# Hidden-activation transposes in the feed-forward phase moved from the tensor engine to DMA transposes on the sync queue

A Trainium2 kernel in raw Bass, reviewed for correctness before it was run.

## The reference

~~~python
import numpy as np
import jax
import jax.numpy as jnp
def _softmax(x, axis=-1):
    return jax.nn.softmax(x, axis=axis)
def _gelu(x):
    return jax.nn.gelu(x, approximate=True)
def _silu(x):
    return jax.nn.silu(x)
def _sigmoid(x):
    return jax.nn.sigmoid(x)
def _layernorm(x, axis=-1, eps=1e-05):
    m = jnp.mean(x, axis=axis, keepdims=True)
    v = jnp.var(x, axis=axis, keepdims=True)
    return (x - m) / jnp.sqrt(v + eps)
def _scatter_add(tgt, idx, src, axis=0):
    return tgt.at[idx].add(src)
def _segment_sum(src, seg, n):
    return jax.ops.segment_sum(src, seg, n)
kernel_name = 'mk_decoder_postln_d1_seqx_r8_4bc967'
def setup_inputs(seed: int=0):
    np.random.seed(seed)
    _w = jnp.asarray
    def _rec_inputs():
        import jax
        import jax.numpy as jnp
        _rk = jax.random.key(seed)
        x = -0.0003929 + 0.9999 * jax.random.normal(jax.random.fold_in(_rk, 1), (32, 64, 512), jnp.float32)
        _lenS = 64 - jax.random.randint(jax.random.fold_in(_rk, 7), (32,), 0, max(1, 64 // 4) + 1, jnp.int32)
        _lenS2 = 64 - jax.random.randint(jax.random.fold_in(_rk, 8), (32,), 0, max(1, 64 // 4) + 1, jnp.int32)
        _ctx_4096P = jax.random.normal(jax.random.fold_in(_rk, 11), (32, 16, 512), jnp.float32)
        _ctx_4096c = jax.random.dirichlet(jax.random.fold_in(_rk, 511), 0.3 * jnp.ones((16,), jnp.float32), (32, 64))
        _ctx_4096t = jnp.einsum('bsk,bkd->bsd', _ctx_4096c, _ctx_4096P)
        _ctx_4096t = _ctx_4096t * jax.lax.rsqrt(jnp.mean(jnp.square(_ctx_4096t)) + 1e-12) * 0.953939
        ctx_4096 = 2.81802e-05 + 1.00001 * (_ctx_4096t + 0.3 * jax.random.normal(jax.random.fold_in(_rk, 611), (32, 64, 512), jnp.float32))
        return (x, ctx_4096)
    x, ctx_4096 = _rec_inputs()
    def _L0_attn_setup():
        import jax, jax.numpy as jnp
        import numpy as np
        B, C, L = (64, 64, 512)
        key = jax.random.key(seed)
        x = jax.random.normal(key, (B, C, L), dtype=jnp.float32)
        return {'x': x}
    _L0_attn_all = _L0_attn_setup()
    _L0_attn_in = {k: v for k, v in _L0_attn_all.items() if k in ()}
    del _L0_attn_all
    def _L0_xattn_setup():
        import jax, jax.numpy as jnp
        import numpy as np
        DIM = 64
        HEADS = 8
        DIM_HEAD = 64
        HIDDEN = HEADS * DIM_HEAD
        SCALE = DIM_HEAD ** (-0.5)
        key = jax.random.key(seed)
        ks = jax.random.split(key, 9)
        b, n = (8, 512)
        std = 1.0 / np.sqrt(DIM)
        return {'q': jax.random.normal(ks[0], (b, DIM, n), jnp.float32), 'k': jax.random.normal(ks[1], (b, DIM, n), jnp.float32), 'v': jax.random.normal(ks[2], (b, DIM, n), jnp.float32), 'Wq': jax.random.normal(ks[3], (HIDDEN, DIM), jnp.float32) * std, 'Wk': jax.random.normal(ks[4], (HIDDEN, DIM), jnp.float32) * std, 'Wv': jax.random.normal(ks[5], (HIDDEN, DIM), jnp.float32) * std, 'Wo': jax.random.normal(ks[6], (DIM, HIDDEN), jnp.float32) * (1.0 / np.sqrt(HIDDEN)), 'bo': jax.random.normal(ks[7], (DIM,), jnp.float32) * 0.01, 'g': jnp.ones((1, DIM, 1), jnp.float32)}
    _L0_xattn_all = _L0_xattn_setup()
    _L0_xattn_in = {k: v for k, v in _L0_xattn_all.items() if k in ('Wq', 'Wk', 'Wv', 'Wo', 'bo', 'g')}
    del _L0_xattn_all
    def _L0_ffn_setup():
        import jax, jax.numpy as jnp
        import numpy as np
        S_BITS = 3
        E_BITS = 4
        GROUP = 32
        HID = 512
        FFN = 1376
        B, S = (4, 256)
        def mx_qdq(x, s_bits=S_BITS, e_bits=E_BITS, group=GROUP):
            bias = 2 ** (e_bits - 1) - 1
            shp = x.shape
            xg = x.reshape(*shp[:-1], shp[-1] // group, group)
            tiny = jnp.float32(1e-30)
            amax = jnp.max(jnp.abs(xg), axis=-1, keepdims=True)
            shared_exp = jnp.floor(jnp.log2(jnp.maximum(amax, tiny))) - bias
            scale = jnp.exp2(shared_exp)
            xs = xg / scale
            p = jnp.clip(jnp.floor(jnp.log2(jnp.maximum(jnp.abs(xs), tiny))), 1 - bias, bias)
            step = jnp.exp2(p - s_bits)
            q = jnp.round(xs / step) * step
            maxval = jnp.exp2(jnp.float32(bias)) * (2.0 - 2.0 ** (-s_bits))
            q = jnp.clip(q, -maxval, maxval)
            dq = (q * scale).reshape(shp)
            return x + jax.lax.stop_gradient(dq - x)
        def mx_linear(x, w):
            return jnp.einsum('bsh,oh->bso', mx_qdq(x), mx_qdq(w))
        key = jax.random.key(seed)
        k1, k2, k3, k4 = jax.random.split(key, 4)
        return {'x': jax.random.normal(k1, (B, S, HID), dtype=jnp.float32), 'w_gate': jax.random.normal(k2, (FFN, HID), dtype=jnp.float32) * 0.02, 'w_up': jax.random.normal(k3, (FFN, HID), dtype=jnp.float32) * 0.02, 'w_down': jax.random.normal(k4, (HID, FFN), dtype=jnp.float32) * 0.02}
    _L0_ffn_all = _L0_ffn_setup()
    _L0_ffn_in = {k: v for k, v in _L0_ffn_all.items() if k in ('w_gate', 'w_up', 'w_down')}
    del _L0_ffn_all
    return {'x': x, 'ctx_4096': ctx_4096, 'L0_xattn_Wq': _L0_xattn_in['Wq'], 'L0_xattn_Wk': _L0_xattn_in['Wk'], 'L0_xattn_Wv': _L0_xattn_in['Wv'], 'L0_xattn_Wo': _L0_xattn_in['Wo'], 'L0_xattn_bo': _L0_xattn_in['bo'], 'L0_xattn_g': _L0_xattn_in['g'], 'L0_ffn_w_gate': _L0_ffn_in['w_gate'], 'L0_ffn_w_up': _L0_ffn_in['w_up'], 'L0_ffn_w_down': _L0_ffn_in['w_down']}
def reference(x, ctx_4096, L0_xattn_Wq, L0_xattn_Wk, L0_xattn_Wv, L0_xattn_Wo, L0_xattn_bo, L0_xattn_g, L0_ffn_w_gate, L0_ffn_w_up, L0_ffn_w_down):
    import jax
    import jax.numpy as jnp
    def _L0_attn_ref(x):
        import jax, jax.numpy as jnp
        import numpy as np
        B, C, L = (64, 64, 512)
        b, c, l = x.shape
        q = jnp.transpose(x, (2, 0, 1))
        scale = jnp.asarray(c, x.dtype) ** 0.5
        scores = jnp.einsum('lnc,lmc->lnm', q, q) / scale
        prob = jax.nn.softmax(scores, axis=-1)
        msg = jnp.einsum('lnm,lmc->lnc', prob, q)
        return x + jnp.transpose(msg, (1, 2, 0))
    def _L0_xattn_ref(q, k, v, Wq, Wk, Wv, Wo, bo, g):
        import jax, jax.numpy as jnp
        import numpy as np
        DIM = 64
        HEADS = 8
        DIM_HEAD = 64
        HIDDEN = HEADS * DIM_HEAD
        SCALE = DIM_HEAD ** (-0.5)
        b = q.shape[0]
        qh = jnp.einsum('bcn,oc->bon', q, Wq).reshape(b, HEADS, DIM_HEAD, -1)
        kh = jnp.einsum('bcn,oc->bon', k, Wk).reshape(b, HEADS, DIM_HEAD, -1)
        vh = jnp.einsum('bcn,oc->bon', v, Wv).reshape(b, HEADS, DIM_HEAD, -1)
        qh = jax.nn.softmax(qh, axis=-2) * SCALE
        kh = jax.nn.softmax(kh, axis=-1)
        context = jnp.einsum('bhdn,bhen->bhde', kh, vh)
        out = jnp.einsum('bhde,bhdn->bhen', context, qh)
        out = out.reshape(b, HIDDEN, -1)
        out = jnp.einsum('bcn,oc->bon', out, Wo) + bo[None, :, None]
        norm = jnp.maximum(jnp.sqrt(jnp.sum(out * out, axis=1, keepdims=True)), 1e-12)
        return out / norm * g * np.sqrt(DIM)
    def _L0_ffn_ref(x, w_gate, w_up, w_down):
        import jax, jax.numpy as jnp
        import numpy as np
        S_BITS = 3
        E_BITS = 4
        GROUP = 32
        HID = 512
        FFN = 1376
        B, S = (4, 256)
        def mx_qdq(x, s_bits=S_BITS, e_bits=E_BITS, group=GROUP):
            bias = 2 ** (e_bits - 1) - 1
            shp = x.shape
            xg = x.reshape(*shp[:-1], shp[-1] // group, group)
            tiny = jnp.float32(1e-30)
            amax = jnp.max(jnp.abs(xg), axis=-1, keepdims=True)
            shared_exp = jnp.floor(jnp.log2(jnp.maximum(amax, tiny))) - bias
            scale = jnp.exp2(shared_exp)
            xs = xg / scale
            p = jnp.clip(jnp.floor(jnp.log2(jnp.maximum(jnp.abs(xs), tiny))), 1 - bias, bias)
            step = jnp.exp2(p - s_bits)
            q = jnp.round(xs / step) * step
            maxval = jnp.exp2(jnp.float32(bias)) * (2.0 - 2.0 ** (-s_bits))
            q = jnp.clip(q, -maxval, maxval)
            dq = (q * scale).reshape(shp)
            return x + jax.lax.stop_gradient(dq - x)
        def mx_linear(x, w):
            return jnp.einsum('bsh,oh->bso', mx_qdq(x), mx_qdq(w))
        g = mx_linear(x, w_gate)
        u = mx_linear(x, w_up)
        return mx_linear(jax.nn.silu(g) * u, w_down)
    x = _layernorm(x + _L0_attn_ref(x), axis=-1)
    x = _layernorm(x + _L0_xattn_ref(x, ctx_4096, ctx_4096, L0_xattn_Wq, L0_xattn_Wk, L0_xattn_Wv, L0_xattn_Wo, L0_xattn_bo, L0_xattn_g), axis=-1)
    x = _layernorm(x + _L0_ffn_ref(x, L0_ffn_w_gate, L0_ffn_w_up, L0_ffn_w_down), axis=-1)
    return x
_drawn_inputs = setup_inputs
def setup_inputs(seed=0):
    import zlib
    import numpy as np
    out = dict(_drawn_inputs(seed))
    spreads = {'L0_xattn_g': (1.0, 0.2)}
    factors = {}
    for name, (base, spread) in spreads.items():
        noise = np.random.default_rng([zlib.crc32(name.encode()), seed]).standard_normal(out[name].shape)
        drawn = base * np.exp(spread * noise) if base else spread * noise
        out[name] = jnp.asarray(drawn.astype(out[name].dtype))
    for name, factor in factors.items():
        out[name] = (out[name] * factor).astype(out[name].dtype)
    return out
~~~

## The kernel before

This version passed the check below.

Parts that the change does not touch are left out, as marked.

~~~python
import itertools
import math
from contextlib import ExitStack
import concourse.bass as bass
from concourse import mybir
from concourse.bass import ds
ALU = mybir.AluOpType
ACT = mybir.ActivationFunctionType
F32 = mybir.dt.float32
BF16 = mybir.dt.bfloat16
FP16 = mybir.dt.float16
FP8 = mybir.dt.float8e4
I32 = mybir.dt.int32
X = mybir.AxisListType.X
XY = mybir.AxisListType.XY
P = 128
class Chain:
    def __init__(self, eng, sem):
        self.eng, self.sem, self.count = eng, sem, 0
    def link(self, ins):
        self.count = self.count + 1
        ins.then_inc(self.sem, 1)
# ... lines 23 to 25 left out
def decoder_kernel(nc, x, ctx_in, Wq, Wk, Wv, Wo, bo, g, w_gate, w_up, w_down, out):
    B, C, L = x.shape
    HID, DIM = Wq.shape
    DH = DIM
    HEADS = HID // DH
    FFN = w_gate.shape[0]
    GRP = 32
    T = B * C // P
    NJ = HID // P
    NT = L // P
    KT = L // P
    FT = (FFN + P - 1) // P
    FR = FFN - (FT - 1) * P
    GX, GH = L // GRP, FFN // GRP
    CH = [(0, 15 * GRP), (15 * GRP, 14 * GRP), (29 * GRP, 14 * GRP)]
    NC = len(CH)
    SCALE = float(DH) ** -0.5
    TINY = 2.0 ** math.floor(math.log2(1e-30))
    LG = L // 4
    CL = 16
    CHUNKS = LG // CL
    with ExitStack() as stack:
        def sb(name, shape, dt=F32):
            return stack.enter_context(nc.sbuf_tensor(name, shape, dt))
        def sem(name):
            return stack.enter_context(nc.semaphore(name))
        banks = stack.enter_context(nc.psum_tensor("banks", [P, 8, 512], F32))
# ... lines 53 to 94 left out
        AREA = 42400
# ... lines 96 to 109 left out
        EK = cut(4 * NJ * L).rearrange("p (s b j n) -> p s b j n", s=2, b=2, j=NJ)
        EQ = cut(4 * NT * HID).rearrange("p (s b i h) -> p s b i h", s=2, b=2, i=NT)
        et_at = off
        ET = cut(2 * 2 * HID).rearrange("p (b i h) -> p b i h", b=2, i=2)
# ... lines 114 to 163 left out
        off = T * L
        hs = cut(4 * FFN).rearrange("p (s n) -> p s n", s=4)
        h8 = cut(FFN // 4).bitcast(FP8)
        hk = [[cut(GH) for _ in range(3)] for _ in range(2)]
        assert off <= T * L + 4 * NJ * L
        off = T * L + 4 * NJ * L
        hq = cut(FFN).bitcast(BF16).rearrange("p (s n) -> p s n", s=2)
        hqT = cut(FT * P).bitcast(BF16).rearrange("p (s f t) -> p s f t", s=2, f=FT)
        yo = cut(2 * L).rearrange("p (s n) -> p s n", s=2)
        xo = cut(2 * L).rearrange("p (s n) -> p s n", s=2)
        assert off <= T * L + 4 * (NJ * L + NT * HID)
        s = Semaphores()
        s.w_turned = sem("w_turned")
        s.x_turned = [sem(f"x_turned{i}") for i in range(2)]
        s.consts = sem("consts")
        s.ln_prep = sem("ln_prep")
        s.ln_rstd = sem("ln_rstd")
        s.h_max_ready = sem("h_max_ready")
        s.small_loaded = sem("small_loaded")
        s.aw_scaled = sem("aw_scaled")
        s.aw_shifted = sem("aw_shifted")
# ... lines 185 to 263 left out
        DN = L // P
        AW = DN + 3
        WF = AW - DN
        ITEMS = 2 * (FT - WF)
        def aw_cols(a):
            return FFN if a < DN else 2 * L
        def item_rows(k):
            return P if k < ITEMS - 2 else FR
        def groups(a):
            return a.rearrange("p (g k) -> p g k", k=GRP)
        def spread(a, n):
            return a.unsqueeze(2).to_broadcast([a.shape[0], n, GRP])
        tiles = range(T)
# ... lines 277 to 306 left out
            (T - 2, "k10"), (T - 3, "p13"), (T - 2, "k11"), (T - 2, "k20"), (T - 2, "k21"),
            (T - 2, "k30"), (T - 2, "k31"), (T - 2, "p00"), (T - 2, "p10"), (T - 2, "p01"), (T - 2, "p11"),
            (T - 2, "p02"), (T - 1, "ctx"), (T - 1, "k00"), (T - 2, "p12"), (T - 2, "p03"),
            (T - 1, "k01"), (T - 2, "p13"), (T - 1, "k10"), (T - 1, "k11"), (T - 1, "k20"),
            (T - 1, "k21"), (T - 1, "k30"), (T - 1, "k31"),
        )
        turn_groups = ((4, "h0"), (4, "h1"), )
        last_groups = (
            (T - 1, "p00"), (T - 1, "p10"), (T - 1, "p01"), (T - 1, "p11"),
            (T - 1, "p02"), (T - 1, "p12"), (T - 1, "p03"), (T - 1, "p13"), (0, "h0"), (0, "h1"),
            (1, "h0"), (1, "h1"), (2, "h0"), (2, "h1"), (3, "h0"), (3, "h1"),
            (4, "h0"), (4, "h1"), (5, "h0"), (5, "h1"), (6, "h0"), (6, "h1"),
            (7, "h0"), (7, "h1"), (8, "h0"), (8, "h1"),
            (9, "h0"), (9, "h1"), (T - 6, "h0"), (T - 6, "h1"), (T - 5, "h0"),
            (T - 5, "h1"), (T - 4, "h0"), (T - 4, "h1"), (T - 3, "h0"), (T - 3, "h1"), (T - 2, "h0"),
            (T - 2, "h1"), (T - 1, "h0"), (T - 1, "h1"),
        )
        tr_no = {}
        for t, group in first_groups:
            tr_no[t, group] = len(tr_no)
        for f in range(6, T - 4):
            for behind, group in slot_groups:
                if f - behind in tiles:
                    tr_no[f - behind, group] = len(tr_no)
        for t, group in middle_groups:
            tr_no[t, group] = len(tr_no)
        for u in range(0, 1):
            for behind, group in turn_groups:
                if u - behind in tiles:
                    tr_no[u - behind, group] = len(tr_no)
        for t, group in last_groups:
            tr_no[t, group] = len(tr_no)
        def aw_group(a):
            return (a, "d1") if a < DN else (a - DN, "gu")
        aw_last = tr_no[aw_group(AW - 1)]
        block = stack.enter_context(nc.Block())
        @block.sync
        def _(sp):
            def load_x(piece):
                sp.dma_start(xt[:, 4 * piece:4 * piece + 4], x_tok[:, 4 * piece:4 * piece + 4]).then_inc(s.x_loaded[piece], 16)
            def load_xq(j):
                sp.dma_start(xq[B * j:B * j + B], x[:, :, LG * j:LG * j + LG]).then_inc(s.xq_loaded, 16)
            def load_aw(a):
                if a >= 3:
                    sp.wait_ge(s.aw_clipped, a - 2)
                if a < DN:
                    sp.dma_start(awst[:, a % 3], w_down[P * a:P * a + P, :]).then_inc(s.aw_loaded[a % 3], 16)
                else:
                    r = P * (a - DN)
                    sp.dma_start(awst[:, a % 3, 0:L], w_gate[r:r + P, :]).then_inc(s.aw_loaded[a % 3], 16)
                    sp.dma_start(awst[:, a % 3, L:2 * L], w_up[r:r + P, :]).then_inc(s.aw_loaded[a % 3], 16)
            def load_ctx(t):
                if t >= 2:
                    sp.wait_ge(s.tr_ready, tr_no[t - 2, "ctx"] + 1)
                    sp.wait_ge(s.klog_ready, 8 * t - 8)
                sp.dma_start(ctxs[:, t % 2], ctx_tok[t]).then_inc(s.ctx_loaded[t % 2], 16)
            def load_item(k):
                if k >= 2:
                    sp.wait_ge(s.w_clipped, k - 1)
                r, n = P * (WF + k // 2), item_rows(k)
                sp.dma_start(wst[0:n, k % 2], (w_gate, w_up)[k % 2][r:r + n, :]).then_inc(s.w_loaded[k % 2], 16)
            def turn_item(k):
                sp.wait_ge(s.w_quantized, k + 1)
                if k == 0:
                    sp.wait_ge(s.b_copied, 2)
                r, n = P * (WF + k // 2), item_rows(k)
                sp.dma_start_transpose((wgT, wuT)[k % 2][:, :, r:r + n], wbf[0:n]).then_inc(s.w_turned, 16)
            def turn_x(u):
                sp.wait_ge(s.xq_ready, u + 1)
                if u >= 2:
                    sp.wait_ge(s.gu_ready, NC * u - NC)
                sp.dma_start_transpose(xqT[:, u % 2], xqb[:, u]).then_inc(s.x_turned[u % 2], 16)
            for piece in range(4):
                load_x(piece)
            load_aw(0)
            for h in range(2):
                sp.dma_start(wqn[:, :, C * h:C * h + C], Wq.rearrange("(t p) c -> p t c", p=P)).then_inc(s.small_loaded, 16)
            for h in range(2):
                sp.dma_start(wkn[:, :, C * h:C * h + C], Wk.rearrange("(t p) c -> p t c", p=P)).then_inc(s.small_loaded, 16)
            sp.dma_start(wvn, Wv.rearrange("(t p) c -> p t c", p=P)).then_inc(s.small_loaded, 16)
            sp.dma_start(won, Wo).then_inc(s.small_loaded, 16)
            for h in range(2):
                sp.dma_start(bo2[C * h:C * h + C, :], bo.rearrange("(c a) -> c a", a=1)).then_inc(s.small_loaded, 16)
                sp.dma_start(g8[C * h:C * h + C, :], g.rearrange("a c b -> (a c) b")).then_inc(s.small_loaded, 16)
            for j in range(4):
                load_xq(j)
# ... lines 393 to 412 left out
            def store(u):
                sp.wait_ge(s.out_ready, u + 1)
                sp.dma_start(out_tok[u], xo[:, u % 2]).then_inc(s.out_stored[u % 2], 16)
            for u in range(T + 7):
                if u < T:
                    turn_x(u)
                if u >= 7:
                    store(u - 7)
            for slot in range(2):
                sp.wait_ge(s.out_stored[slot], 8 * T)
        @block.gpsimd
        def _(pool):
            ch = Chain(pool, s.pool_chain)
            ch.link(pool.memset(ident[:], 0.0))
            ch.link(pool.affine_select(out=ident[:], in_=ident[:], compare_op=ALU.not_equal, fill=1.0, base=0,
                                       pattern=[[-1, P]], channel_multiplier=1))
            pool.tensor_copy(ident_bf[:], ident[:]).then_inc(s.consts, 1)
            pool.memset(eps_tile[:], 1e-5).then_inc(s.consts, 1)
            ch.link(pool.memset(quarter[:], 0.0))
# ... lines 432 to 442 left out
            def scale_g8():
                pool.wait_ge(s.small_loaded, 16 * 10)
                ch.link(pool.tensor_scalar(g8[:], g8[:], float(C) ** 0.5, 1.0, ALU.mult, ALU.mult))
                pool.tensor_tensor(bog[:], bo2[:], g8[:], ALU.mult).then_inc(s.g8_ready, 1)
            def shift_aw(a):
                n = aw_cols(a)
                pool.wait_ge(s.aw_scaled, a + 1)
                group_scales(*(v[:, a % 3, 0:n // GRP] for v in (aw_amax, aw_inv, aw_scale)))
                w = groups(awst[:, a % 3, 0:n])
                pool.tensor_tensor(w, w, spread(aw_inv[:, a % 3, 0:n // GRP], n // GRP), ALU.mult).then_inc(s.aw_shifted, 1)
            def dequant_aw(a):
                n = aw_cols(a)
                pool.wait_ge(s.aw_clipped, a + 1)
                if a >= 2:
                    pool.wait_ge(s.tr_ready, tr_no[aw_group(a - 2)] + 1)
                pool.tensor_tensor(groups(awbf[:, a % 2, 0:n]), groups(aw8[:, 0:n]),
                                  spread(aw_scale[:, a % 3, 0:n // GRP], n // GRP), ALU.mult).then_inc(s.aw_quantized, 1)
            def shift_item(k):
                n = item_rows(k)
                pool.wait_ge(s.w_scaled, k + 1)
                group_scales(*(v[0:n, k % 2] for v in (w_amax, w_inv, w_scale)))
                w = groups(wst[0:n, k % 2])
                pool.tensor_tensor(w, w, spread(w_inv[0:n, k % 2], GX), ALU.mult).then_inc(s.w_shifted, 1)
            def norm_scores(c):
                pool.wait_ge(s.score_sums_ready, c + 1)
# ... lines 468 to 470 left out
            def rsqrt(t, var, read, mv, vare, neg_mean, rstd, shift, done):
# ... lines 472 to 476 left out
                ch.link(pool.tensor_tensor(rstd[:], vare[:], minus_half[:, 0:1], ALU.pow))
                pool.tensor_tensor(shift[:], neg_mean[:], rstd[:], ALU.mult).then_inc(done, 1)
            def x1_rsqrt(t):
                rsqrt(t, s.x1_var, s.x1_ready, mv1, vare1, neg_mean1, rstd1, shift1, s.x1_rstd)
# ... lines 481 to 491 left out
            def norm_p(f, i, par):
                pool.wait_ge(s.q_rec_ready, 4 * f + i + 1)
                e = EQ[:, f % 2, par, i].rearrange("p (h d) -> p h d", d=DH)
                r = qsum[:, i, par].unsqueeze(2).to_broadcast([P, HEADS, DH])
                pool.tensor_tensor(e, e, r, ALU.mult).then_inc(s.p_ready, 1)
            def shift_x(t):
                pool.wait_ge(s.x_scaled, t + 1)
# ... lines 499 to 769 left out
        def _(dve):
# ... lines 771 to 829 left out
            def add_msg(c, h):
# ... lines 831 to 834 left out
                dve.scalar_tensor_tensor(out=r, in0=r, scalar=2.0, in1=m, op0=ALU.mult, op1=ALU.add
                                         ).then_inc(s.msg_added, 1)
            def ln_stats(src, st, mv, done):
                ch.link(dve.bn_stats(st[:], src))
                dve.bn_aggr(mv[:], st[:]).then_inc(done, 1)
# ... lines 840 to 846 left out
            def q_shift(f, i):
                if f >= 2 and i == 0:
                    dve.wait_ge(s.tr_ready, tr_no[f - 2, "p13"] + 1)
                dve.tensor_tensor(EQ[:, f % 2, :, i].rearrange("p b (h d) -> p b h d", d=DH), q_pair,
                                  qmax[:, i].unsqueeze(3).to_broadcast([P, 2, HEADS, DH]),
# ... lines 852 to 858 left out
            def scale_g(t):
# ... lines 860 to 863 left out
                for par in range(2):
                    dve.wait_ge(s.gt_ready, 2 * t + par + 1)
                    dve.tensor_tensor(GTs[:, par], bank[7 - par][:, 0:NJ * C].rearrange("p (j o) -> p j o", j=NJ),
                                      krec[:, par].unsqueeze(2).to_broadcast([P, NJ, C]),
                                      ALU.mult).then_inc(s.gt_copied, 1)
            def norm_y(t):
                dve.wait_ge(s.rn_spread, t + 1)
                dve.wait_ge(s.y_biased, t + 1)
                dve.scalar_tensor_tensor(out=Ysb, in0=bank[7][:], scalar=1e12, in1=Ysb,
                                         op0=ALU.min, op1=ALU.mult).then_inc(s.y_normed, 1)
            def x1_stats(t):
                if t:
# ... lines 876 to 889 left out
            def quantize_x(t):
                dve.wait_ge(s.x_shifted, t + 1)
                ch.link(to_fp8(x8, xy))
                dve.tensor_tensor(groups(xqb[:, t]), groups(x8), spread(xk[2], GX), ALU.mult).then_inc(s.xq_ready, 1)
            def multiply_h(u, c):
                c0, w = CH[c]
                m = NC * u + c
                dve.wait_ge(s.silu_ready, m + 1)
                h = hs[:, u % 4, c0:c0 + w]
                dve.tensor_tensor(h, h, bank[2 * (m % 2) + 1][:, 0:w], ALU.mult).then_inc(s.h_ready, 1)
            def scale_hidden(u):
                dve.wait_ge(s.h_ready, NC * u + NC)
                if u >= 2:
                    dve.wait_ge(s.hy_ready, u - 1)
                if u >= 2:
                    dve.wait_ge(s.hq_ready, u - 1)
                dve.tensor_reduce(hk[u % 2][0], groups(hs[:, u % 4]), X, ALU.max, apply_absolute_value=True
                                  ).then_inc(s.h_max_ready, 1)
# ... lines 908 to 911 left out
            def clip_hidden(u):
                dve.wait_ge(s.hy_ready, u + 1)
                if u:
                    dve.wait_ge(s.hq_ready, u)
                to_fp8(h8, hs[:, u % 4]).then_inc(s.h_clipped, 1)
            def dequant_hidden(u):
                dve.wait_ge(s.h_clipped, u + 1)
                if u >= 2:
                    dve.wait_ge(s.tr_ready, tr_no[u - 2, "h1"] + 1)
                else:
                    dve.wait_ge(s.tr_ready, tr_no[T - 1, "p13"] + 1)
                dve.tensor_tensor(groups(hq[:, u % 2]), groups(h8), spread(hk[u % 2][2], GH), ALU.mult
                                  ).then_inc(s.hq_ready, 1)
            def add_down(u):
                dve.wait_ge(s.down_part, 2 * u + 2)
                if u >= 2:
                    dve.wait_ge(s.out_ready, u - 1)
                dve.tensor_tensor(yo[:, u % 2], xt[:, u], bank[6 + u % 2], ALU.add).then_inc(s.down_added, 1)
# ... lines 930 to 1459 left out
        def _(act):
# ... lines 1461 to 1491 left out
            def swap_up(piece):
                act.wait_ge(s.x_loaded[piece], 16)
                copy(xsw[0:C, 4 * piece:4 * piece + 4], xt[C:P, 4 * piece:4 * piece + 4]).then_inc(s.swapped_up, 1)
            def spread_probs(c):
                act.wait_ge(s.pT_ready, c + 1)
# ... lines 1497 to 1508 left out
            def exp_k(f, i, par):
                if f >= 2 and i == 0:
                    act.wait_ge(s.tr_ready, tr_no[f - 2, f"k3{par}"] + 1)
                    act.wait_ge(s.gt_copied, 2 * f - 2)
                act.wait_ge(s.k_max_ready, 8 * f + 2 * i + par + 1)
# ... lines 1514 to 1518 left out
            def copy_ctx(t):
                n = tr_no[t, "ctx"]
                act.wait_ge(s.tr_ready, n + 1)
                if t:
                    act.wait_ge(s.a_done, 4 * t)
                else:
                    act.wait_ge(s.pT_ready, CHUNKS)
                copy(ctxT, bank[4 + n % 2].rearrange("p (i c) -> p i c", i=NT)).then_inc(s.tr_copied, 1)
            def copy_k(t, i, par):
                n = tr_no[t, f"k{i}{par}"]
                act.wait_ge(s.tr_ready, n + 1)
                if (t or i >= 2) and par == 0:
                    act.wait_ge(s.a_done, 4 * t - 1 + i)
                if t == 0 and i == 0 and par == 0:
                    act.wait_ge(s.pd_ready, CHUNKS)
                copy(ET[:, par, i % 2], bank[4 + n % 2]).then_inc(s.tr_copied, 1)
            def copy_p(t, par, j):
                n = tr_no[t, f"p{par}{j}"]
                act.wait_ge(s.tr_ready, n + 1)
                if t and par == 0:
                    act.wait_ge(s.y_done, 4 * t - 3 + j)
                copy(PTs[:, par, j], bank[4 + n % 2]).then_inc(s.tr_copied, 1)
            def norm_x1(t):
                act.wait_ge(s.x1_rstd, t + 1)
# ... lines 1543 to 1546 left out
            def copy_a(t):
                act.wait_ge(s.a_done, 4 * t + 4)
                if t:
                    act.wait_ge(s.gt_ready, 2 * t)
                copy(ATs, bank[6][:]).then_inc(s.at_copied, 1)
            def bias_y(t):
                act.wait_ge(s.y_done, 4 * t + 4)
                if t:
                    act.wait_ge(s.x2_added, t)
                else:
                    act.wait_ge(s.tr_ready, aw_last + 1)
                    act.wait_ge(s.g8_ready, 1)
                act.activation(Ysb, bank[7][:], ACT.Identity, scale=g8[:, 0:1], bias=bog[:, 0:1]).then_inc(s.y_biased, 1)
            def square_y(t):
# ... lines 1561 to 1563 left out
                else:
                    act.wait_ge(s.tr_ready, aw_last + 1)
                act.activation(Ysq, bank[7][:], ACT.Square, bias=bo2[:, 0:1]).then_inc(s.y_squared, 1)
            def log_ss(t):
# ... lines 1568 to 1573 left out
                c0, w = CH[c]
                m = NC * u + c
                act.wait_ge(s.gu_ready, m + 1)
                if u >= 4:
                    act.wait_ge(s.h_clipped, u - 3)
                act.activation(hs[:, u % 4, c0:c0 + w], bank[2 * (m % 2)][:, 0:w], ACT.Silu).then_inc(s.silu_ready, 1)
            def copy_h(u, r):
                n = tr_no[u, f"h{r}"]
                act.wait_ge(s.tr_ready, n + 1)
                if u >= 2:
                    act.wait_ge(s.down_part, 2 * u + r - 3)
                src = bank[4 + n % 2].bitcast(BF16).rearrange("p (f n) -> p f n", n=P)
                if r == 0:
                    copy(hqT[:, u % 2, 0:6], src[:, 0:6]).then_inc(s.tr_copied, 1)
                else:
                    copy(hqT[:, u % 2, 6:FT - 1], src[:, 0:FT - 7])
                    copy(hqT[0:FR, u % 2, FT - 1], src[0:FR, FT - 7]).then_inc(s.tr_copied, 1)
            def out_prep(u):
                k = u % 2
                act.wait_ge(s.ln_var, u + 1)
                if u >= 2:
                    act.wait_ge(s.ln_rstd, u - 1)
                act.activation(neg_mean_o[:, k:k + 1], mv_o[:, k, 0:1], ACT.Copy, scale=-1.0)
# ... lines 1597 to 2042 left out
            copy_p(T - 1, 1, 2)
            copy_p(T - 1, 0, 3)
            copy_p(T - 1, 1, 3)
            bias_y(T - 1)
            square_y(T - 1)
            norm_x2(T - 2)
            copy_h(0, 0)
            silu(2, 2)
            silu(3, 0)
            copy_h(0, 1)
            exp_table()
            log_ss(T - 1)
            exp_rn(T - 1)
            copy_h(1, 0)
            silu(3, 1)
            silu(3, 2)
            copy_h(1, 1)
            silu(4, 0)
            silu(4, 1)
            silu(4, 2)
            silu(5, 0)
            silu(5, 1)
            copy_h(2, 0)
            silu(5, 2)
            out_prep(0)
            copy_h(2, 1)
            silu(6, 0)
            out_prep(1)
            result(0)
            copy_h(3, 0)
            silu(6, 1)
            silu(6, 2)
            copy_h(3, 1)
            norm_x2(T - 1)
            result(1)
            silu(7, 0)
            copy_h(4, 0)
            silu(7, 1)
            copy_h(4, 1)
            silu(7, 2)
            out_prep(2)
            result(2)
            silu(8, 0)
            copy_h(5, 0)
            silu(8, 1)
            out_prep(3)
            copy_h(5, 1)
            silu(8, 2)
            result(3)
            out_prep(4)
            silu(9, 0)
            copy_h(6, 0)
            silu(9, 1)
            copy_h(6, 1)
            result(4)
            silu(9, 2)
            out_prep(5)
            copy_h(7, 0)
            copy_h(7, 1)
            silu(T - 6, 0)
            out_prep(6)
            silu(T - 6, 1)
            silu(T - 6, 2)
            result(5)
            silu(T - 5, 0)
            silu(T - 5, 1)
            silu(T - 5, 2)
            copy_h(8, 0)
            silu(T - 4, 0)
            silu(T - 4, 1)
            copy_h(8, 1)
            silu(T - 4, 2)
            out_prep(7)
            result(6)
            silu(T - 3, 0)
            copy_h(9, 0)
            copy_h(9, 1)
            silu(T - 3, 1)
            out_prep(8)
            silu(T - 3, 2)
            result(7)
            copy_h(T - 6, 0)
            silu(T - 2, 0)
            out_prep(9)
            copy_h(T - 6, 1)
            result(8)
            silu(T - 2, 1)
            silu(T - 2, 2)
            result(9)
            copy_h(T - 5, 0)
            silu(T - 1, 0)
            copy_h(T - 5, 1)
            silu(T - 1, 1)
            copy_h(T - 4, 0)
            out_prep(T - 6)
            silu(T - 1, 2)
            out_prep(T - 5)
            result(T - 6)
            copy_h(T - 4, 1)
            copy_h(T - 3, 0)
            result(T - 5)
            copy_h(T - 3, 1)
            copy_h(T - 2, 0)
            out_prep(T - 4)
            copy_h(T - 2, 1)
            result(T - 4)
            out_prep(T - 3)
            copy_h(T - 1, 0)
            result(T - 3)
            copy_h(T - 1, 1)
            out_prep(T - 2)
            result(T - 2)
            out_prep(T - 1)
            for u in range(20, T + 5):
                if u in tiles:
                    silu(u, 1)
                if u - 3 in tiles:
                    copy_h(u - 3, 1)
                if u in tiles:
                    silu(u, 2)
                if u - 4 in tiles:
                    out_prep(u - 4)
                result(u - 5)
                if u + 1 in tiles:
                    silu(u + 1, 0)
                if u - 2 in tiles:
                    copy_h(u - 2, 0)
        @block.tensor
        def _(pe):
            def project(w):
                if w == 0:
                    pe.wait_ge(s.consts, 4)
                    pe.wait_ge(s.small_loaded, 16 * 10)
# ... lines 2176 to 2192 left out
            def transpose_down(a, r):
# ... lines 2194 to 2196 left out
                if n >= 2:
                    pe.wait_ge(s.tr_copied, n - 1)
                else:
                    pe.wait_ge(s.b_copied, 2)
                o = bank[4 + n % 2].bitcast(BF16)
                f0, f1 = ((0, 8), (8, FT))[r]
                for f in range(f0, f1):
                    m = P if f < FT - 1 else FR
                    last = pe.transpose(o[0:m, P * (f - f0):P * (f - f0) + P], awbf[:, a % 2, P * f:P * f + m], ident_bf[:])
                last.then_inc(s.tr_ready, 1)
            def transpose_gu(f):
                n = tr_no[f, "gu"]
                a = DN + f
                pe.wait_ge(s.aw_quantized, a + 1)
                pe.wait_ge(s.tr_copied, n - 1)
                o = bank[4 + n % 2].bitcast(BF16)
                for k in range(2 * KT):
                    last = pe.transpose(o[:, P * k:P * k + P], awbf[:, a % 2, P * k:P * k + P], ident_bf[:])
                last.then_inc(s.tr_ready, 1)
            def scores(c):
                if c == 0:
# ... lines 2218 to 2265 left out
            def transpose_ctx(t):
# ... lines 2267 to 2272 left out
                for i in range(NT):
                    last = pe.transpose(bank[4 + n % 2][:, P * i:P * i + P], ctxs[:, t % 2, P * i:P * i + P], ident[:])
                last.then_inc(s.tr_ready, 1)
            def transpose_k(t, i, par):
                n = tr_no[t, f"k{i}{par}"]
                if i == 0:
                    pe.wait_ge(s.k_exp_done, 8 * t + 7 + par)
                if n >= 2:
                    pe.wait_ge(s.tr_copied, n - 1)
                else:
                    pe.wait_ge(s.b_copied, 2)
                for j in range(NJ):
                    last = pe.transpose(bank[4 + n % 2][:, P * j:P * j + P],
                                        EK[:, t % 2, par, j, P * i:P * i + P], ident[:])
                last.then_inc(s.tr_ready, 1)
            def transpose_p(t, par, j):
                n = tr_no[t, f"p{par}{j}"]
                if j == 0:
                    pe.wait_ge(s.p_ready, 8 * t + 7 + par)
                pe.wait_ge(s.tr_copied, n - 1)
                for i in range(NT):
                    last = pe.transpose(bank[4 + n % 2][:, P * i:P * i + P],
                                        EQ[:, t % 2, par, i, P * j:P * j + P], ident[:])
                last.then_inc(s.tr_ready, 1)
            def a_product(t, i):
                if i == 0:
                    pe.wait_ge(s.tr_copied, tr_no[t, "ctx"] + 1)
                    if t:
                        pe.wait_ge(s.gt_copied, 2 * t)
                    else:
                        pe.wait_ge(s.msg_added, 2 * CHUNKS)
                pe.wait_ge(s.tr_copied, tr_no[t, f"k{i}1"] + 1)
                for par in range(2):
                    rows = slice(C * par, C * par + C)
# ... lines 2307 to 2322 left out
            def y_product(t, j):
                if j == 0:
                    pe.wait_ge(s.gt_copied, 2 * t + 2)
                pe.wait_ge(s.tr_copied, max(tr_no[t, f"p0{j}"], tr_no[t, f"p1{j}"]) + 1)
                for par in range(2):
                    last = pe.matmul(bank[7][C * par:C * par + C, :], GTs[:, par, j], PTs[:, par, j],
# ... lines 2329 to 2349 left out
                    pe.wait_ge(s.h_ready, m - 1)
                for o, wT in ((bank[2 * (m % 2)], wgT), (bank[2 * (m % 2) + 1], wuT)):
                    for f in range(KT):
                        last = pe.matmul(o[:, 0:w], xqT[:, u % 2, f], wT[:, f, c0:c0 + w],
                                         start=(f == 0), stop=(f == KT - 1))
                last.then_inc(s.gu_ready, 1)
            def transpose_h(u, r):
                n = tr_no[u, f"h{r}"]
                pe.wait_ge(s.hq_ready, u + 1)
                pe.wait_ge(s.tr_copied, n - 1)
                f0, f1 = ((0, 6), (6, FT))[r]
                o = bank[4 + n % 2].bitcast(BF16)
                for f in range(f0, f1):
                    m = P if f < FT - 1 else FR
                    last = pe.transpose(o[0:m, P * (f - f0):P * (f - f0) + P], hq[:, u % 2, P * f:P * f + m], ident_bf[:])
                last.then_inc(s.tr_ready, 1)
            def down(u, r):
                pe.wait_ge(s.tr_copied, tr_no[u, f"h{r}"] + 1)
                if r == 0:
                    if u == 0:
                        pe.wait_ge(s.gt_copied, 2 * T)
                    elif u == 1:
                        pe.wait_ge(s.y_normed, T)
                    else:
                        pe.wait_ge(s.down_added, u - 1)
                f0, f1 = ((0, 6), (6, FT))[r]
                for f in range(f0, f1):
                    m = P if f < FT - 1 else FR
                    last = pe.matmul(bank[6 + u % 2], hqT[0:m, u % 2, f], wdT[0:m, f], start=(f == 0), stop=(f == FT - 1))
                last.then_inc(s.down_part, 1)
            scores(0)
            scores(1)
# ... lines 2382 to 2783 left out
            y_product(T - 2, 3)
            a_product(T - 1, 1)
            transpose_k(T - 1, 3, 0)
            transpose_k(T - 1, 3, 1)
            a_product(T - 1, 2)
            for u in range(0, 1):
                if u - 4 in tiles:
                    transpose_h(u - 4, 0)
                    transpose_h(u - 4, 1)
                if u - 1 in tiles:
                    gate_up(u - 1, 0)
                    gate_up(u - 1, 1)
                if u - 4 in tiles:
                    down(u - 4, 0)
                if u - 1 in tiles:
# ... lines 2799 to 2819 left out
            y_product(T - 1, 1)
            transpose_p(T - 1, 0, 3)
            transpose_p(T - 1, 1, 3)
            y_product(T - 1, 2)
            y_product(T - 1, 3)
            gate_up(2, 2)
            transpose_h(0, 0)
            gate_up(3, 0)
            transpose_h(0, 1)
            sum_squares(T - 1)
            down(0, 0)
            transpose_h(1, 0)
            down(0, 1)
            gate_up(3, 1)
            gate_up(3, 2)
            transpose_h(1, 1)
            down(1, 0)
            gate_up(4, 0)
            gate_up(4, 1)
            gate_up(4, 2)
            down(1, 1)
            gate_up(5, 0)
            transpose_h(2, 0)
            gate_up(5, 1)
            gate_up(5, 2)
            transpose_h(2, 1)
            down(2, 0)
            gate_up(6, 0)
            gate_up(6, 1)
            transpose_h(3, 0)
            down(2, 1)
            gate_up(6, 2)
            transpose_h(3, 1)
            down(3, 0)
            transpose_h(4, 0)
            gate_up(7, 0)
            transpose_h(4, 1)
            gate_up(7, 1)
            gate_up(7, 2)
            down(3, 1)
            down(4, 0)
            transpose_h(5, 0)
            down(4, 1)
            transpose_h(5, 1)
            gate_up(8, 0)
            gate_up(8, 1)
            down(5, 0)
            gate_up(8, 2)
            down(5, 1)
            transpose_h(6, 0)
            transpose_h(6, 1)
            gate_up(9, 0)
            gate_up(9, 1)
            down(6, 0)
            gate_up(9, 2)
            down(6, 1)
            transpose_h(7, 0)
            gate_up(T - 6, 0)
            transpose_h(7, 1)
            gate_up(T - 6, 1)
            down(7, 0)
            gate_up(T - 6, 2)
            down(7, 1)
            gate_up(T - 5, 0)
            gate_up(T - 5, 1)
            gate_up(T - 5, 2)
            transpose_h(8, 0)
            gate_up(T - 4, 0)
            transpose_h(8, 1)
            gate_up(T - 4, 1)
            down(8, 0)
            gate_up(T - 4, 2)
            down(8, 1)
            gate_up(T - 3, 0)
            transpose_h(9, 0)
            transpose_h(9, 1)
            gate_up(T - 3, 1)
            down(9, 0)
            gate_up(T - 3, 2)
            transpose_h(T - 6, 0)
            gate_up(T - 2, 0)
            down(9, 1)
            transpose_h(T - 6, 1)
            gate_up(T - 2, 1)
            down(T - 6, 0)
            gate_up(T - 2, 2)
            down(T - 6, 1)
            transpose_h(T - 5, 0)
            transpose_h(T - 5, 1)
            gate_up(T - 1, 0)
            gate_up(T - 1, 1)
            transpose_h(T - 4, 0)
            down(T - 5, 0)
            down(T - 5, 1)
            gate_up(T - 1, 2)
            transpose_h(T - 4, 1)
            down(T - 4, 0)
            transpose_h(T - 3, 0)
            down(T - 4, 1)
            down(T - 3, 0)
            transpose_h(T - 3, 1)
            transpose_h(T - 2, 0)
            down(T - 3, 1)
            transpose_h(T - 2, 1)
            down(T - 2, 0)
            transpose_h(T - 1, 0)
            transpose_h(T - 1, 1)
            down(T - 2, 1)
            down(T - 1, 0)
            down(T - 1, 1)
_INS = ["x", "ctx_4096", "L0_xattn_Wq", "L0_xattn_Wk", "L0_xattn_Wv", "L0_xattn_Wo", "L0_xattn_bo", "L0_xattn_g",
        "L0_ffn_w_gate", "L0_ffn_w_up", "L0_ffn_w_down"]
def kernel(**inputs):
# ... lines 2933 to 2937 left out
    for name in _INS:
        a = np.ascontiguousarray(inputs[name])
        arrays[f"in_{name}_dram"] = a
        args.append(nc.dram_tensor(f"in_{name}_dram", a.shape, mybir.dt.from_np(a.dtype), kind="ExternalInput").ap())
    out = nc.dram_tensor("out_0_dram", inputs["x"].shape, F32, kind="ExternalOutput").ap()
# ... lines 2943 to 2946 left out
~~~

## The change

The quantized hidden tile `hq` was transposed on the tensor engine in two groups through PSUM banks 4 and 5, and the scalar engine then copied it into `hqT`. The change pads each `hq` slot from 1376 to 1408 columns and lets one `dma_start_transpose` per tile write `hqT` directly, as is already done for the activations in `turn_x`. Two semaphores, `h_turned`, one per slot, order the DMA with the vector engine's next write of `hq` and with the down projection. This takes 32 transpose groups off the tensor engine and their copies off the scalar engine.

~~~diff
--- before.py
+++ after.py
@@ -166,16 +166,17 @@
         h8 = cut(FFN // 4).bitcast(FP8)
         hk = [[cut(GH) for _ in range(3)] for _ in range(2)]
         assert off <= T * L + 4 * NJ * L
         off = T * L + 4 * NJ * L
-        hq = cut(FFN).bitcast(BF16).rearrange("p (s n) -> p s n", s=2)
+        hq = cut(FT * P).bitcast(BF16).rearrange("p (s n) -> p s n", s=2)
         hqT = cut(FT * P).bitcast(BF16).rearrange("p (s f t) -> p s f t", s=2, f=FT)
         yo = cut(2 * L).rearrange("p (s n) -> p s n", s=2)
         xo = cut(2 * L).rearrange("p (s n) -> p s n", s=2)
         assert off <= T * L + 4 * (NJ * L + NT * HID)
         s = Semaphores()
         s.w_turned = sem("w_turned")
         s.x_turned = [sem(f"x_turned{i}") for i in range(2)]
+        s.h_turned = [sem(f"h_turned{i}") for i in range(2)]
         s.consts = sem("consts")
         s.ln_prep = sem("ln_prep")
         s.ln_rstd = sem("ln_rstd")
         s.h_max_ready = sem("h_max_ready")
@@ -309,18 +310,12 @@
             (T - 2, "p02"), (T - 1, "ctx"), (T - 1, "k00"), (T - 2, "p12"), (T - 2, "p03"),
             (T - 1, "k01"), (T - 2, "p13"), (T - 1, "k10"), (T - 1, "k11"), (T - 1, "k20"),
             (T - 1, "k21"), (T - 1, "k30"), (T - 1, "k31"),
         )
-        turn_groups = ((4, "h0"), (4, "h1"), )
+        turn_groups = ()
         last_groups = (
             (T - 1, "p00"), (T - 1, "p10"), (T - 1, "p01"), (T - 1, "p11"),
-            (T - 1, "p02"), (T - 1, "p12"), (T - 1, "p03"), (T - 1, "p13"), (0, "h0"), (0, "h1"),
-            (1, "h0"), (1, "h1"), (2, "h0"), (2, "h1"), (3, "h0"), (3, "h1"),
-            (4, "h0"), (4, "h1"), (5, "h0"), (5, "h1"), (6, "h0"), (6, "h1"),
-            (7, "h0"), (7, "h1"), (8, "h0"), (8, "h1"),
-            (9, "h0"), (9, "h1"), (T - 6, "h0"), (T - 6, "h1"), (T - 5, "h0"),
-            (T - 5, "h1"), (T - 4, "h0"), (T - 4, "h1"), (T - 3, "h0"), (T - 3, "h1"), (T - 2, "h0"),
-            (T - 2, "h1"), (T - 1, "h0"), (T - 1, "h1"),
+            (T - 1, "p02"), (T - 1, "p12"), (T - 1, "p03"), (T - 1, "p13"),
         )
         tr_no = {}
         for t, group in first_groups:
             tr_no[t, group] = len(tr_no)
@@ -329,12 +324,8 @@
                 if f - behind in tiles:
                     tr_no[f - behind, group] = len(tr_no)
         for t, group in middle_groups:
             tr_no[t, group] = len(tr_no)
-        for u in range(0, 1):
-            for behind, group in turn_groups:
-                if u - behind in tiles:
-                    tr_no[u - behind, group] = len(tr_no)
         for t, group in last_groups:
             tr_no[t, group] = len(tr_no)
         def aw_group(a):
             return (a, "d1") if a < DN else (a - DN, "gu")
@@ -375,8 +366,13 @@
                 sp.wait_ge(s.xq_ready, u + 1)
                 if u >= 2:
                     sp.wait_ge(s.gu_ready, NC * u - NC)
                 sp.dma_start_transpose(xqT[:, u % 2], xqb[:, u]).then_inc(s.x_turned[u % 2], 16)
+            def turn_h(u):
+                sp.wait_ge(s.hq_ready, u + 1)
+                if u >= 2:
+                    sp.wait_ge(s.down_part, 2 * u - 2)
+                sp.dma_start_transpose(hqT[:, u % 2], hq[:, u % 2]).then_inc(s.h_turned[u % 2], 16)
             for piece in range(4):
                 load_x(piece)
             load_aw(0)
             for h in range(2):
@@ -415,8 +411,10 @@
                 sp.dma_start(out_tok[u], xo[:, u % 2]).then_inc(s.out_stored[u % 2], 16)
             for u in range(T + 7):
                 if u < T:
                     turn_x(u)
+                if 0 <= u - 3 < T:
+                    turn_h(u - 3)
                 if u >= 7:
                     store(u - 7)
             for slot in range(2):
                 sp.wait_ge(s.out_stored[slot], 8 * T)
@@ -916,12 +914,12 @@
                 to_fp8(h8, hs[:, u % 4]).then_inc(s.h_clipped, 1)
             def dequant_hidden(u):
                 dve.wait_ge(s.h_clipped, u + 1)
                 if u >= 2:
-                    dve.wait_ge(s.tr_ready, tr_no[u - 2, "h1"] + 1)
+                    dve.wait_ge(s.h_turned[u % 2], 16 * (u // 2))
                 else:
                     dve.wait_ge(s.tr_ready, tr_no[T - 1, "p13"] + 1)
-                dve.tensor_tensor(groups(hq[:, u % 2]), groups(h8), spread(hk[u % 2][2], GH), ALU.mult
+                dve.tensor_tensor(groups(hq[:, u % 2, 0:FFN]), groups(h8), spread(hk[u % 2][2], GH), ALU.mult
                                   ).then_inc(s.hq_ready, 1)
             def add_down(u):
                 dve.wait_ge(s.down_part, 2 * u + 2)
                 if u >= 2:
@@ -1576,19 +1574,8 @@
                 act.wait_ge(s.gu_ready, m + 1)
                 if u >= 4:
                     act.wait_ge(s.h_clipped, u - 3)
                 act.activation(hs[:, u % 4, c0:c0 + w], bank[2 * (m % 2)][:, 0:w], ACT.Silu).then_inc(s.silu_ready, 1)
-            def copy_h(u, r):
-                n = tr_no[u, f"h{r}"]
-                act.wait_ge(s.tr_ready, n + 1)
-                if u >= 2:
-                    act.wait_ge(s.down_part, 2 * u + r - 3)
-                src = bank[4 + n % 2].bitcast(BF16).rearrange("p (f n) -> p f n", n=P)
-                if r == 0:
-                    copy(hqT[:, u % 2, 0:6], src[:, 0:6]).then_inc(s.tr_copied, 1)
-                else:
-                    copy(hqT[:, u % 2, 6:FT - 1], src[:, 0:FT - 7])
-                    copy(hqT[0:FR, u % 2, FT - 1], src[0:FR, FT - 7]).then_inc(s.tr_copied, 1)
             def out_prep(u):
                 k = u % 2
                 act.wait_ge(s.ln_var, u + 1)
                 if u >= 2:
@@ -2045,129 +2032,93 @@
             copy_p(T - 1, 1, 3)
             bias_y(T - 1)
             square_y(T - 1)
             norm_x2(T - 2)
-            copy_h(0, 0)
             silu(2, 2)
             silu(3, 0)
-            copy_h(0, 1)
             exp_table()
             log_ss(T - 1)
             exp_rn(T - 1)
-            copy_h(1, 0)
             silu(3, 1)
             silu(3, 2)
-            copy_h(1, 1)
             silu(4, 0)
             silu(4, 1)
             silu(4, 2)
             silu(5, 0)
             silu(5, 1)
-            copy_h(2, 0)
             silu(5, 2)
             out_prep(0)
-            copy_h(2, 1)
             silu(6, 0)
             out_prep(1)
             result(0)
-            copy_h(3, 0)
             silu(6, 1)
             silu(6, 2)
-            copy_h(3, 1)
             norm_x2(T - 1)
             result(1)
             silu(7, 0)
-            copy_h(4, 0)
             silu(7, 1)
-            copy_h(4, 1)
             silu(7, 2)
             out_prep(2)
             result(2)
             silu(8, 0)
-            copy_h(5, 0)
             silu(8, 1)
             out_prep(3)
-            copy_h(5, 1)
             silu(8, 2)
             result(3)
             out_prep(4)
             silu(9, 0)
-            copy_h(6, 0)
             silu(9, 1)
-            copy_h(6, 1)
             result(4)
             silu(9, 2)
             out_prep(5)
-            copy_h(7, 0)
-            copy_h(7, 1)
             silu(T - 6, 0)
             out_prep(6)
             silu(T - 6, 1)
             silu(T - 6, 2)
             result(5)
             silu(T - 5, 0)
             silu(T - 5, 1)
             silu(T - 5, 2)
-            copy_h(8, 0)
             silu(T - 4, 0)
             silu(T - 4, 1)
-            copy_h(8, 1)
             silu(T - 4, 2)
             out_prep(7)
             result(6)
             silu(T - 3, 0)
-            copy_h(9, 0)
-            copy_h(9, 1)
             silu(T - 3, 1)
             out_prep(8)
             silu(T - 3, 2)
             result(7)
-            copy_h(T - 6, 0)
             silu(T - 2, 0)
             out_prep(9)
-            copy_h(T - 6, 1)
             result(8)
             silu(T - 2, 1)
             silu(T - 2, 2)
             result(9)
-            copy_h(T - 5, 0)
             silu(T - 1, 0)
-            copy_h(T - 5, 1)
             silu(T - 1, 1)
-            copy_h(T - 4, 0)
             out_prep(T - 6)
             silu(T - 1, 2)
             out_prep(T - 5)
             result(T - 6)
-            copy_h(T - 4, 1)
-            copy_h(T - 3, 0)
             result(T - 5)
-            copy_h(T - 3, 1)
-            copy_h(T - 2, 0)
             out_prep(T - 4)
-            copy_h(T - 2, 1)
             result(T - 4)
             out_prep(T - 3)
-            copy_h(T - 1, 0)
             result(T - 3)
-            copy_h(T - 1, 1)
             out_prep(T - 2)
             result(T - 2)
             out_prep(T - 1)
             for u in range(20, T + 5):
                 if u in tiles:
                     silu(u, 1)
-                if u - 3 in tiles:
-                    copy_h(u - 3, 1)
                 if u in tiles:
                     silu(u, 2)
                 if u - 4 in tiles:
                     out_prep(u - 4)
                 result(u - 5)
                 if u + 1 in tiles:
                     silu(u + 1, 0)
-                if u - 2 in tiles:
-                    copy_h(u - 2, 0)
         @block.tensor
         def _(pe):
             def project(w):
                 if w == 0:
@@ -2352,21 +2303,11 @@
                     for f in range(KT):
                         last = pe.matmul(o[:, 0:w], xqT[:, u % 2, f], wT[:, f, c0:c0 + w],
                                          start=(f == 0), stop=(f == KT - 1))
                 last.then_inc(s.gu_ready, 1)
-            def transpose_h(u, r):
-                n = tr_no[u, f"h{r}"]
-                pe.wait_ge(s.hq_ready, u + 1)
-                pe.wait_ge(s.tr_copied, n - 1)
-                f0, f1 = ((0, 6), (6, FT))[r]
-                o = bank[4 + n % 2].bitcast(BF16)
-                for f in range(f0, f1):
-                    m = P if f < FT - 1 else FR
-                    last = pe.transpose(o[0:m, P * (f - f0):P * (f - f0) + P], hq[:, u % 2, P * f:P * f + m], ident_bf[:])
-                last.then_inc(s.tr_ready, 1)
             def down(u, r):
-                pe.wait_ge(s.tr_copied, tr_no[u, f"h{r}"] + 1)
                 if r == 0:
+                    pe.wait_ge(s.h_turned[u % 2], 16 * (u // 2) + 16)
                     if u == 0:
                         pe.wait_ge(s.gt_copied, 2 * T)
                     elif u == 1:
                         pe.wait_ge(s.y_normed, T)
@@ -2786,11 +2727,8 @@
             transpose_k(T - 1, 3, 0)
             transpose_k(T - 1, 3, 1)
             a_product(T - 1, 2)
             for u in range(0, 1):
-                if u - 4 in tiles:
-                    transpose_h(u - 4, 0)
-                    transpose_h(u - 4, 1)
                 if u - 1 in tiles:
                     gate_up(u - 1, 0)
                     gate_up(u - 1, 1)
                 if u - 4 in tiles:
@@ -2822,109 +2760,77 @@
             transpose_p(T - 1, 1, 3)
             y_product(T - 1, 2)
             y_product(T - 1, 3)
             gate_up(2, 2)
-            transpose_h(0, 0)
             gate_up(3, 0)
-            transpose_h(0, 1)
             sum_squares(T - 1)
             down(0, 0)
-            transpose_h(1, 0)
             down(0, 1)
             gate_up(3, 1)
             gate_up(3, 2)
-            transpose_h(1, 1)
             down(1, 0)
             gate_up(4, 0)
             gate_up(4, 1)
             gate_up(4, 2)
             down(1, 1)
             gate_up(5, 0)
-            transpose_h(2, 0)
             gate_up(5, 1)
             gate_up(5, 2)
-            transpose_h(2, 1)
             down(2, 0)
             gate_up(6, 0)
             gate_up(6, 1)
-            transpose_h(3, 0)
             down(2, 1)
             gate_up(6, 2)
-            transpose_h(3, 1)
             down(3, 0)
-            transpose_h(4, 0)
             gate_up(7, 0)
-            transpose_h(4, 1)
             gate_up(7, 1)
             gate_up(7, 2)
             down(3, 1)
             down(4, 0)
-            transpose_h(5, 0)
             down(4, 1)
-            transpose_h(5, 1)
             gate_up(8, 0)
             gate_up(8, 1)
             down(5, 0)
             gate_up(8, 2)
             down(5, 1)
-            transpose_h(6, 0)
-            transpose_h(6, 1)
             gate_up(9, 0)
             gate_up(9, 1)
             down(6, 0)
             gate_up(9, 2)
             down(6, 1)
-            transpose_h(7, 0)
             gate_up(T - 6, 0)
-            transpose_h(7, 1)
             gate_up(T - 6, 1)
             down(7, 0)
             gate_up(T - 6, 2)
             down(7, 1)
             gate_up(T - 5, 0)
             gate_up(T - 5, 1)
             gate_up(T - 5, 2)
-            transpose_h(8, 0)
             gate_up(T - 4, 0)
-            transpose_h(8, 1)
             gate_up(T - 4, 1)
             down(8, 0)
             gate_up(T - 4, 2)
             down(8, 1)
             gate_up(T - 3, 0)
-            transpose_h(9, 0)
-            transpose_h(9, 1)
             gate_up(T - 3, 1)
             down(9, 0)
             gate_up(T - 3, 2)
-            transpose_h(T - 6, 0)
             gate_up(T - 2, 0)
             down(9, 1)
-            transpose_h(T - 6, 1)
             gate_up(T - 2, 1)
             down(T - 6, 0)
             gate_up(T - 2, 2)
             down(T - 6, 1)
-            transpose_h(T - 5, 0)
-            transpose_h(T - 5, 1)
             gate_up(T - 1, 0)
             gate_up(T - 1, 1)
-            transpose_h(T - 4, 0)
             down(T - 5, 0)
             down(T - 5, 1)
             gate_up(T - 1, 2)
-            transpose_h(T - 4, 1)
             down(T - 4, 0)
-            transpose_h(T - 3, 0)
             down(T - 4, 1)
             down(T - 3, 0)
-            transpose_h(T - 3, 1)
-            transpose_h(T - 2, 0)
             down(T - 3, 1)
-            transpose_h(T - 2, 1)
             down(T - 2, 0)
-            transpose_h(T - 1, 0)
-            transpose_h(T - 1, 1)
             down(T - 2, 1)
             down(T - 1, 0)
             down(T - 1, 1)
 _INS = ["x", "ctx_4096", "L0_xattn_Wq", "L0_xattn_Wk", "L0_xattn_Wv", "L0_xattn_Wo", "L0_xattn_bo", "L0_xattn_g",
~~~

## The check

The check is the build for the chip, then a run in the instruction-level simulator with its race detector on. The run must end, and the outputs must be finite and agree with the reference within bounds. The ways it can end:

A. it passes
B. a data race: two accesses to the same memory (SBUF, PSUM or DRAM) that nothing orders, a PSUM bank conflict among them
C. a semaphore race: a wait that different increments can meet, or an increment or clear that is not ordered with a wait and can change what the wait sees
D. deadlock or hang: instructions wait on each other for ever, whether the build finds the cycle, the simulator stops, or the run times out
E. NaN or inf turns up in an output or on the way
F. wrong values: finite, but they differ from the reference by more than the check allows
G. a read of memory that was never written or still holds another tile's data, or an access out of bounds
H. the build refuses the kernel: no space, an operand or instruction that the hardware rules do not allow, or a check of the builder such as low-precision accumulation
I. the chip stops the program with an error

## The review, before the run

Sizes: T=16, FFN=1376, FT=11, FR=96, NC=3.

**Space and layout.** `cut(FT * P)` is 1408 fp32, or two bf16 slots of 1408. `hq`, `hqT`, `yo` and `xo` take 1408+1408+1024+1024 = 4864 of 8192 words, so the assert holds. Slot pitch is 2816 bytes and `hqT` starts 5632 bytes after `hq`; both are multiples of 32. The transpose has the form of `turn_x`, with 11 blocks of 128 instead of 4. It gives `hqT[p, f, t] = hq[t, 128f+p]`, the layout that `down` contracts with `wdT[0:m, f]`.

**`hq` reuse.** `dequant_hidden(u)` waits `s.h_turned[u % 2], 16 * (u // 2)`. For u=2 that is 16 (turn 0), for u=3 16 (turn 1), for u=4 32 (turns 0 and 2). For u<2 the wait on `p13` of T-1 still covers the last reads of the `EQ` bytes underneath.

**`hqT` reuse.** `turn_h(u)` waits `down_part >= 2u-2`, which is both halves of `down(u-2)`; PE issues the halves in tile order. `down(u,0)` waits `16*(u//2)+16`, exactly its own turn. `down(u,1)` follows on the same engine.

**Semaphores.** Turn u+2 needs `hq_ready` u+3, and that dequant has already waited for turn u. One slot's semaphore never has two DMAs in flight.

**Orders lost with `tr_copied`.** `down` no longer waits for `tr_copied`, but `y_product(T-1,3)` waits for the `p03` and `p13` copies. Those follow the `wdT` copies in the numbering. Banks 6 and 7 keep their waits on `gt_copied`, `y_normed` and `down_added`. The `h` groups came last in `tr_no`, so earlier numbers and bank parities do not move. The removed `turn_groups` loop never produced an entry, since 0-4 is not a tile.

**Transpose streams.** Every transpose visible is on `sp`, so the rule in the Trainium skill's DMA page against two transposing streams is respected.

**Deadlock.** SP now does `turn_x(v)`, `turn_h(v-3)`, `store(v-7)` in order.
- `down(u)` needs `turn_x(u+3)`, hence `gate_up(u+1,2)`. PE has issued it each time; for example `down(1,0)` follows `gate_up(3,2)`, and `down(12,0)` follows `gate_up(15,2)`.
- `gate_up(8,0)` needs `store(0)`. `result(0)` sits after `silu(6,0)` and `out_prep(1)`, both available by then.
- `result(9)` needs `store(7)` at trip 14, hence `turn_h(11)` and `down(9,1)`. PE issues that before `gate_up(14,1)`, and `result(9)` follows `silu(14,2)`.
- `dequant_hidden(u)` now needs `quantize_x(u+1)` earlier on DVE. The old PE order already forced this, through `transpose_h(u-2,1)`, for all u>=2 except 3, 7 and 8. In those three the x path should be well ahead, but the DVE list is not shown.
- The trips reach `turn_h(15)` at 18 and `store(15)` at 22.

**Least trusted place: the pad of `hq`.** Dequant writes `hq[:, u % 2, 0:FFN]`, while the DMA reads all 1408 columns. Columns 1376 to 1407 are never written as `hq`. They hold old fp32 `EQ` words: 688-703 for slot 0 and 1392-1407 for slot 1.

They were written, so they are not virgin memory. Their writers are ordered through `p_ready`, `tr_ready` and `hq_ready`, so there is no race.

Read as bf16, the low halves carry arbitrary bits. About one in 256 has an all-ones exponent, so roughly eight NaN or inf patterns per slot are likely. They land only in `hqT[96:128, :, 10]`, and `down` reads `hqT[0:m]` with m=FR=96, so no arithmetic sees them. The risk is only a simulator check on values that a DMA moves.

**Numerics.** The transpose copies bf16 exactly, and the matmul operands and order are unchanged.

Chances: A 66%, B 5%, C 2%, D 9%, E 9%, F 2%, G 3%, H 3%, I 1%.

Forecast: A

## The result

The version produced NaN or inf.

~~~text
NonfiniteError: big has 11 nan elements, 0.006103515625%
~~~

## The repair

A later version passed the same check. Against the failing version:

~~~diff
--- before.py
+++ after.py
@@ -912,18 +912,19 @@
                 if u:
                     dve.wait_ge(s.hq_ready, u)
                 to_fp8(h8, hs[:, u % 4]).then_inc(s.h_clipped, 1)
             def dequant_hidden(u):
                 dve.wait_ge(s.h_clipped, u + 1)
                 if u >= 2:
                     dve.wait_ge(s.h_turned[u % 2], 16 * (u // 2))
                 else:
                     dve.wait_ge(s.tr_ready, tr_no[T - 1, "p13"] + 1)
+                    ch.link(dve.memset(hq[:, u, FFN:FT * P], 0.0))
                 dve.tensor_tensor(groups(hq[:, u % 2, 0:FFN]), groups(h8), spread(hk[u % 2][2], GH), ALU.mult
                                   ).then_inc(s.hq_ready, 1)
             def add_down(u):
                 dve.wait_ge(s.down_part, 2 * u + 2)
                 if u >= 2:
                     dve.wait_ge(s.out_ready, u - 1)
                 dve.tensor_tensor(yo[:, u % 2], xt[:, u], bank[6 + u % 2], ALU.add).then_inc(s.down_added, 1)
             def out_stats(u):
                 dve.wait_ge(s.down_added, u + 1)
~~~

## Why

**The fault.** The change widens each slot of `hq` from 1376 to 1408 columns and transposes the whole slot:

`sp.dma_start_transpose(hqT[:, u % 2], hq[:, u % 2])`

The only writer of `hq` covers the first 1376 columns:

`dve.tensor_tensor(groups(hq[:, u % 2, 0:FFN]), ...)`

No line writes columns 1376 to 1407. They therefore hold what those bytes held before. `hq` is cut from offset `T * L + 4 * NJ * L`, which by the asserts is where `EQ` lies, so the pad holds fp32 values of the attention phase. Seen as bf16, each fp32 word is two elements. The upper half is a finite number, but the lower half is low mantissa bits, and any pattern can occur there.

**The arithmetic of the message.** 11 elements at 0.006103515625% makes a total of 180224, which is 128 × 1408. That is one whole slot of `hq`, pad included, and equally one slot of `hqT` (128 × 11 × 128). The checked value is thus an operand of a single hidden transpose.

The pad of one slot has 128 × 32 = 4096 bf16 elements, of which 2048 are lower halves. About one in 256 random patterns has an all-ones exponent, and nearly all of those are NaN. Eight are expected, and 11 fits.

**Why the old code did not trip.** It never touched a pad. `transpose_h` used `m = P if f < FT - 1 else FR`, and `copy_h` copied the last block with `hqT[0:FR, u % 2, FT - 1]`. `turn_item` also hands the DMA only the valid rows, `wbf[0:n]`.

**The repair.** One line does it:

`ch.link(dve.memset(hq[:, u, FFN:FT * P], 0.0))`

It stands in the `else` branch, so it runs for u = 0 and u = 1, once per slot. It comes after the wait on `tr_no[T - 1, "p13"]`, when the last reads of the old `EQ` data are over. It comes before the `tensor_tensor` that increments `hq_ready`, for which `turn_h` waits. Later tiles write only `0:FFN`, so the zeros stay.

The semaphores, waits and instruction orders that the change introduced are the same in the version that passed. They have nothing to do with this failure.

The memset makes every element the DMA moves defined and finite. It does not alter the result: the pad lands only in `hqT[96:128, :, 10]`, and `down` reads `hqT[0:m, u % 2, f]` with m = 96 there. By the code, the bad values could not have reached the output.

**Not settled.** The message names `big`, whose declaration is not among the printed lines. It does not say whether the source read or the destination write was checked, nor which tile it was. The first hidden transpose is the likely one, since a slot without any NaN would be rare.

## On a chip

Going by the code, the chip's output would not suffer from the stale pad: its values land in rows 96 to 127 of the last `hqT` block, and `down` multiplies only rows 0 to 95 of it. Only the simulator's check on moved values is shown to object; no run on a chip is shown.

## The review in hindsight

The review found the unwritten pad, named it the least trusted place, and predicted "roughly eight NaN or inf patterns per slot". It then forecast A with E at 9%.

The step that went wrong is "They land only in `hqT[96:128, :, 10]`, and `down` reads `hqT[0:m]` with m=FR=96, so no arithmetic sees them." That is true, and it answers whether the output is harmed. It does not answer whether the simulator refuses a NaN in the operand of a DMA transpose.

The next sentence, "The risk is only a simulator check on values that a DMA moves", names exactly the open question. The review cited nothing to settle it and, with E at 9%, leaned towards finiteness being judged only where values are computed with, although ending E reads "in an output or on the way".

The code gave a strong hint before any run. No line writes `hq[:, s, FFN:FT * P]`. The printed accesses of the old code to a ragged last block are trimmed: `FR` in `transpose_h` and `copy_h`, and `wbf[0:n]` in `turn_item`. With eight NaN patterns expected in the first transposed slot, a check there would fire almost surely, so E deserved far more weight.

## What to carry to other kernels

When a transfer is widened to a padded shape, list the columns it moves and find the line that writes each of them. Padding over recycled memory may hold anything even where it counts as written, and old fp32 data read as bf16 gives a NaN or inf pattern in about one lower half in 256 when the low mantissa bits are arbitrary. The simulator run above rejected such values in an operand of a DMA transpose although no later matmul reads them, so "nobody consumes the pad" does not close the question. Zero the pad of each slot, check that waits order the zeroing after the last access to the old data and before the first transfer, and check that no later write reaches the pad.
